# A change to a kernel

A Trainium2 kernel in raw Bass. Each change is traced through the code before it is run; then its result is given, and at the end why.

## The inputs

The reference program's inputs, by name, type and shape:

~~~text
x: float32 [6250, 128]
src: int32 [200000]
dst: int32 [200000]
edge_attr_32: float32 [200000, 32]
L0_gnn_W1: float32 [128, 128]
L0_gnn_b1: float32 [128]
L0_gnn_W2: float32 [128, 128]
L0_gnn_b2: float32 [128]
L1_gnn_W1: float32 [160, 128]
L1_gnn_b1: float32 [128]
L1_gnn_W2: float32 [256, 128]
L1_gnn_b2: float32 [128]
~~~

## The kernel

This version passes the check below. Parts that the changes do not touch are left out, as marked.

~~~python
from contextlib import ExitStack
import concourse.bass as bass
from concourse import mybir
F32 = mybir.dt.float32
BF16 = mybir.dt.bfloat16
F16 = mybir.dt.float16
I32 = mybir.dt.int32
ALU = mybir.AluOpType
ACT = mybir.ActivationFunctionType
AX = mybir.AxisListType
P = 128
N = 6250
E = 200000
D = 128
DE = 32
GB = 4
NG = 13
NB = GB * NG
NP = NB * P
GN = GB * P
TC = 4
CE = TC * P
SLOTS = 8
HALF = SLOTS // 2
NCH = 392
NT = NCH * TC
EP = NT * P
# ... lines 28 to 47 left out
CW = 64
SB = (N + P - 1) // P
RANGES = 16
RT = 34
DT = RANGES * RT
ROW_WORDS = DE + 2
RANGE_ROWS = P * SB
# ... lines 55 to 59 left out
UNIT_TILES = [4, 3] * 7
DU = len(UNIT_TILES)
FIRST_TURN = DT // (SLOTS * TC)
EARLY = 1
PACED = (11, 4)
KEYS = W * SB
# ... lines 66 to 80 left out
def build(nc, t, out):
    with ExitStack() as ctx:
# ... lines 83 to 86 left out
        def sem(name):
            return ctx.enter_context(nc.semaphore(name))
        tables = [nc.dram_tensor(f"table{k}", (NP, D), F32, kind="Internal").ap() for k in range(3)]
# ... lines 90 to 98 left out
        ident, iota, partition, spare_row = consts[:, 0:P], consts[:, P:2 * P], consts[:, 2 * P:2 * P + 1], consts[:, 2 * P + 1:kept]
# ... lines 100 to 112 left out
        edge_w = sb("edge_w", [P, TC, D])
# ... lines 114 to 123 left out
        def carve(columns, dt=F32):
            a = used[0]
            used[0] += columns
            assert used[0] <= SB * STRIP
            return region_a[:, a:a + columns].bitcast(dt)
# ... lines 129 to 132 left out
        hot_lo = carve(HT * P, BF16).rearrange("p (s t n) -> p s t n", s=2, t=HT)
        hot_hi = carve(HT * NB, BF16).rearrange("p (s t n) -> p s t n", s=2, t=HT)
        tile_min = carve(NT, I32)
        tile_max = carve(NT, I32)
        rows_i = carve(CQ * CE, I32)
        part_columns = region_a[:, VB * 2 * P:VB * 3 * P].bitcast(I32)
        assert VB * 5 * P <= SB * STRIP
        split_edges = region_a[:, 0:VB * 2 * P].rearrange("p (v k e) -> p v k e", v=VB, k=2)
        used[0] = 0
        counts = [carve(SB * STRIP // 2, BF16).rearrange("p (h d) -> p h d", h=SB) for _ in range(2)]
        used[0] = 0
        h2 = carve(NP)
        attr = carve(SLOTS * P).rearrange("p (s d) -> p s d", s=SLOTS)
        block_attr = carve(SB * DE)
        landed = carve(SB * ROW_WORDS, I32).rearrange("p (b c) -> p b c", c=ROW_WORDS)
# ... lines 148 to 153 stand in the diff
        x1 = region_b[:, 0:NB * D].rearrange("p (b d) -> p b d", d=D)
        a = SB * P
        blank = region_b[:, a:a + SB * ROW_WORDS].bitcast(I32)
        a += SB * ROW_WORDS
        block_of_edge = region_b[:, a:a + DT // 2].bitcast(BF16)
        a += DT // 2
        edge_src = region_b[:, a:a + DT].bitcast(I32)
        a += DT
        slot_f = [region_b[:, a + j * RANK_BATCH * RT:a + (j + 1) * RANK_BATCH * RT] for j in range(3)]
        assert a + 3 * RANK_BATCH * RT <= NB * PARTS * D // 2
        a = NB * D
        source_hot = [region_b[:, a + j * 512:a + (j + 1) * 512] for j in range(2)]
        target_hot = [region_b[:, a + (2 + j) * 512:a + (3 + j) * 512] for j in range(2)]
        block_msgs = [region_b[:, a + (4 + j) * 512:a + (5 + j) * 512] for j in range(2)]
        attr_turned = [region_b[:, a + 6 * 512 + j * P:a + 6 * 512 + (j + 1) * P] for j in range(2)]
# ... lines 169 to 182 left out
        messages_of = region_c[:, 0:NB * D].rearrange("p (b d) -> p b d", d=D)
# ... lines 184 to 203 left out
        idx = sb("idx", [P, 2, HALF * TC], I32)
# ... lines 205 to 210 left out
        rows = sb("rows", [P, SLOTS, TC * D])
        onehot = sb("onehot", [P, 2, TC, CW])
# ... lines 213 to 229 left out
        def by_node(slots):
            return [a.rearrange("p (b d) -> p b d", d=D) for a in slots]
        normed, tab, own = by_node(pair(0)), by_node(pair(2)), by_node(pair(4))
        feat = pair(6)
        searched_out, greatest = rows_flat[:, 0:NT], rows_flat[:, NT:2 * NT]
        rest = [onehot_x[:], onehot[:].rearrange("p k t n -> p (k t n)").rearrange("p (b d) -> p b d", d=D)]
        ps_sum = [ps("ps_sum0", [P, 512]), ps("ps_sum1", [P, 512])]
        ps_extra = ps("ps_extra", [P, 512])
        ps_pre = [ps("ps_pre0", [P, 512]), ps("ps_pre1", [P, 512])]
        ps_turn = ps("ps_turn", [P, 512])
        ps_node = ps("ps_node", [P, 512])
        ps_feat = ps("ps_feat", [P, 512])
        turn_bank, node_bank, own_bank = [ps_turn, ps_pre[0]], [ps_node, ps_pre[1]], [ps_feat, ps_extra]
        count_banks = [ps_pre[0], ps_pre[1], ps_turn, ps_extra]
        loaded = sem("loaded")
        setup_ready = sem("setup_ready")
# ... lines 246 to 251 stand in the diff
        before_ready = sem("before_ready")
        starts_ready = sem("starts_ready")
        edges_read = sem("edges_read")
        searched = sem("searched")
        tiles_found = sem("tiles_found")
        node_tiles_gathered = sem("node_tiles_gathered")
        per_node_ready = sem("per_node_ready")
# ... lines 259 to 269 left out
        held = dict.fromkeys(("dve", "act", "pool", "sp"), sem("held"))
# ... lines 271 to 293 left out
        C = {k: sem(f"count_{k}") for k in ("hot", "built", "evacuated", "stored_a", "stored_b", "loaded_a", "loaded_b")}
# ... lines 295 to 301 left out
        def gather_sems(name, every=True, apart=HALF):
            gathered = [sem(f"gathered_{s}_{name}") for s in range(SLOTS // apart)]
            return {"every": every, "apart": apart, "gathered": gathered} | {k: sem(f"{k}_{name}") for k in (
# ... lines 305 to 308 left out
        msg_pass = gather_sems("msg", True, 1)
        attr_loaded = [sem("attr_loaded_a"), sem("attr_loaded_b")]
        pre_ready = sem("pre_ready")
        rows_added = sem("rows_added")
        msgs_ready = sem("msgs_ready")
        B = {k: sem(f"block_{k}") for k in ("landed", "prepared", "turned", "spread", "attr", "source", "pre",
# ... lines 315 to 351 left out
        def _(sp):
            sp.dma_start(rows_i[0:CR, :], t["dst_rows"].rearrange("r q e -> r (q e)")).then_inc(rows_loaded, 16)
            sp.dma_start(edge_src, t["src_t"][:, 0:DT]).then_inc(loaded, 16)
# ... lines 355 to 359 left out
            sp.dma_start(msg_w[:], t["L1_gnn_W1"][0:D, :]).then_inc(loaded, 16)
            sp.dma_start(msg_b[:], t["L1_gnn_b1"].rearrange("(a d) -> a d", a=1).to_broadcast([P, D])).then_inc(loaded, 16)
            sp.dma_start(upd_w[:], t["L1_gnn_W2"].rearrange("(k p) d -> p k d", k=2)).then_inc(loaded, 16)
            def load_bias(name):
                sp.dma_start(bias_row[:], t[name].rearrange("(a d) -> a d", a=1).to_broadcast([P, D])).then_inc(bias_loaded, 16)
# ... lines 365 to 369 left out
            sp.dma_start(tile_min, tiles_dram[0:1, :].to_broadcast([P, NT])).then_inc(tiles_moved, 16)
            sp.dma_start(tile_max, tiles_dram[1:2, :].to_broadcast([P, NT])).then_inc(tiles_moved, 16)
# ... lines 372 to 377 left out
            for j in range(TC):
                sp.dma_start(edge_w[DE * j:DE * (j + 1), j, :], t["L1_gnn_W1"][D:D + DE, :]).then_inc(edge_w_loaded, 16)
# ... lines 380 to 385 left out
            def store_table(n):
                table = tables[n].rearrange("(g b p) d -> g p b d", b=GB, p=P)
                for g in range(NG):
                    sp.wait_ge(G["tab"], group(n, g) + 1)
                    sp.dma_start(table[g], messages_of[:, g * GB:(g + 1) * GB] if n == 2 else tab[g % 2]
                                 ).then_inc(tab_stored[g % 2], 16)
            def load_blocks(k):
# ... lines 393 to 426 stand in the diff
                                 ).then_inc(e["idx_" + "ab"[h]], 16)
                for h in range(2):
                    load_indices(turn_at(first, 0), h)
                with sp.Fori(0, turns) as i:
                    for h in range(2):
                        if messages:
                            sp.wait_ge(e["added"], i * SLOTS + HALF * (h + 1))
                            sp.dma_start(attr[:, h * HALF:(h + 1) * HALF],
                                         t["attr_t"][:, bass.ds(turn_at(first, i) * SLOTS + h * HALF, HALF)]
                                         ).then_inc(attr_loaded[h], 16)
                    for h in range(2):
                        for s in range(h * HALF, (h + 1) * HALF, e["apart"]):
                            sp.wait_ge(e["gathered"][s // e["apart"]], (i + 1) * (16 * TC * e["apart"]))
                        load_indices(turn_at(first, i) + 1, h)
                for h in range(2):
                    sp.wait_ge(e["idx_" + "ab"[h]], turns * 16 + 16)
                    sp.sem_inc(held["sp"], 1)
# ... lines 444 to 461 left out
                    flagged = sp.value_load(flag[0:1, 0:1], min_val=0, max_val=1)
                else:
                    with sp.If(flagged < 1):
                        shared(n)
                with sp.If(flagged > 0):
                    full(n)
            sp.wait_ge(dense_done, 2)
# ... lines 469 to 474 stand in the diff
                load_mixed()
            with sp.If(flagged > 0):
                load_edges(msg_pass, 0, TURNS, True)
            rows_out = out.rearrange("(g b p) d -> g p b d", b=GB, p=P)
            for g in range(NG):
                sp.wait_ge(fin["out"], g + 1)
                sp.dma_start(rows_out[g], normed[g % 2]).then_inc(fin[f"stored_{g % 2}"], 16)
# ... lines 482 to 484 left out
        def _(pool):
            def gather_turn(e, n, i):
                for h in range(2):
                    pool.wait_ge(e["idx_" + "ab"[h]], i * 16 + 16)
                    for k in range(HALF * TC):
                        s, j = h * HALF + k // TC, k % TC
                        if j == 0:
                            pool.wait_ge(e["added"], i * SLOTS + s + 1)
                            pool.sem_inc(held["pool"])
                        nc.gpsimd.indirect_dma_start(
                            rows[:, s, j * D:(j + 1) * D], None, tables[n],
                            bass.IndirectOffsetOnAxis(ap=idx[:, h, k:k + 1], axis=0),
                        ).then_inc(e["gathered"][s // e["apart"]], 16)
# ... lines 498 to 503 stand in the diff
            def scatter(r, pace=lambda k: None):
                pool.wait_ge(ranked, r + 1)
                pool.wait_ge(rows_staged[r % 2], 16 * (r // 2 + 1))
                for k in range(RT):
                    if k == RT // 2 and 1 <= r < RANGES - 1:
                        pool.wait_ge(scattered[(r - 1) % 4], ((r - 1) // 4 + 1) * RT * 16)
                        stage(r + 1)
                    pace(k)
                    nc.gpsimd.indirect_dma_start(
                        permuted, bass.IndirectOffsetOnAxis(ap=slot_of_edge[:, r * RT + k:r * RT + k + 1], axis=0),
# ... lines 514 to 524 left out
            with pool.If(mixed < 1):
                tiles = t["dst_rows"].rearrange("r q (t e) -> (r q t) e", e=P)
                for q, blocks in enumerate(SEARCHES):
                    pool.wait_ge(tiles_found, q + 1)
                    for b in blocks:
                        nc.gpsimd.indirect_dma_start(
                            node_tiles[:, b].bitcast(I32), None, tiles,
                            bass.IndirectOffsetOnAxis(ap=tile_of_i[:, b:b + 1], axis=0)).then_inc(node_tiles_gathered, 16)
            pool.wait_ge(blanked, 16 * (RANGES + 1))
            scatter(0)
            pool.wait_ge(starts_moved, 16)
            for b in range(VB):
                nc.gpsimd.indirect_dma_start(
                    visit_start[:, b:b + 1], None, starts_dram,
                    bass.IndirectOffsetOnAxis(ap=visit_plan[:, 0, b:b + 1], axis=0)).then_inc(starts_gathered, 16)
            pool.wait_ge(visit_rows_ready, 1)
            for b in range(VB):
                nc.gpsimd.indirect_dma_start(
                    visit_edges[:, b].rearrange("p k e -> p (k e)"), None, t["edge_rows"],
                    bass.IndirectOffsetOnAxis(ap=visit_row[:, b:b + 1], axis=0)).then_inc(visits_gathered, 16)
            for r in range(1, EARLY):
                scatter(r)
            for n in range(2):
# ... lines 548 to 550 left out
                if n == 0:
# ... lines 552 to 556 left out
                    with pool.If(turns > 1):
                        with pool.Fori(1, turns) as i:
# ... lines 559 to 561 left out
                else:
                    with pool.If(flagged < 1):
                        gather(shared_passes[n], n, pool.value_load(turns_i[0:1, 1:2], min_val=1, max_val=TURNS))
                        for r in range(EARLY + PACED[0], RANGES):
                            scatter(r, lambda k: beside_strips((r - EARLY - PACED[0]) * RT + k))
                with pool.If(flagged > 0):
                    gather(full_passes[n], n, TURNS)
                    if n:
                        for r in range(EARLY + PACED[0], RANGES):
# ... lines 571 to 577 stand in the diff
        def _(pe):
            mm = nc.tensor.matmul
            pe.wait_ge(loaded, 16 * N_LOADS)
            pe.wait_ge(setup_ready, 1)
            mixed = mixed_of(pe)
            with pe.If(mixed > 0):
                mm(ps_node[:, 0:NB], zero_bf[:], zero_bf[:, 0:NB], start=True, stop=False, skip_group_check=True)
                pe.sem_inc(hist_used, 2)
                with pe.Fori(0, HSTEPS) as i:
                    for s in range(2):
                        pe.wait_ge(lo_ready, i * 2 + s + 1)
                        pe.wait_ge(hi_ready, i * 2 + s + 1)
                        for j in range(HT):
                            last = mm(ps_node[:, 0:NB], hot_lo[:, s, j], hot_hi[:, s, j], start=False, stop=False,
                                      skip_group_check=True)
                        last.then_inc(hist_used, 1)
# ... lines 594 to 596 left out
                mm(ps_turn[:, 0:NB], above, count[:], start=True, stop=True).then_inc(before_ready, 1)
                mm(ps_feat[:, 0:NB], ones[:], count[:], start=True, stop=True).then_inc(before_ready, 1)
            rank_banks = [ps_pre[0], ps_pre[1], ps_turn, ps_feat]
            def sum_ranks(r):
                pe.wait_ge(rank_hot, r + 1)
                for c, (t0, t1) in enumerate(TILE_GROUPS):
# ... lines 603 to 606 left out
                    mm(out_cols, minus_upto[:], tile_first(block_hot[r % 2])[:, t0:t1], start=False, stop=True).then_inc(rank_summed, 1)
# ... lines 608 to 610 left out
            nc.tensor.transpose(ps_sum[0][0:NB, 0:P], starts[:, 0], ident).then_inc(starts_turned, 1)
            for r in range(RANKS_BEFORE_STARTS, RANKS_BEFORE_STARTS + 2):
                sum_ranks(r)
            with pe.If(mixed < 1):
                pe.wait_ge(per_node_ready, 1)
                nc.tensor.transpose(ps_sum[1][:, 0:SB], per_node[:], ident[0:SB, 0:SB]).then_inc(per_node_turned, 1)
            for r in range(RANKS_BEFORE_STARTS + 2, RANGES):
                sum_ranks(r)
            def turn(to, of):
                for b in range(GB):
                    last = nc.tensor.transpose(to[:, b * P:(b + 1) * P], of(b), ident)
                return last
            def node_phase(n):
                def turned(g):
# ... lines 625 to 629 left out
                    turn(turn_bank[g % 2], lambda b: normed[g % 2][:, b]).then_inc(G["turned"], 1)
                def products(g):
# ... lines 632 to 636 left out
                    for b in range(GB):
                        last = mm(node_bank[g % 2][:, b * D:(b + 1) * D], feat[g % 2][:, b * P:(b + 1) * P], w, start=True, stop=True)
                    last.then_inc(G["products"], 1)
                def own_turned(g):
# ... lines 641 to 644 left out
                    turn(own_bank[g % 2], lambda b: own[g % 2][:, b]).then_inc(G["own_turned"], 1)
                def back(g):
                    if g >= 2:
                        pe.wait_ge(G["x1"], g - 1)
                    turn(own_bank[g % 2], lambda b: agg[:, g * GN + b * P:g * GN + (b + 1) * P]).then_inc(G["back"], 1)
# ... lines 650 to 665 left out
            def sum_chunk(e, i, s, lhs):
                c = i * SLOTS + s
                if e["every"]:
                    more = pe.value_load(chunk_window[0:1, 1, bass.ds(c, 1)], min_val=0, max_val=NP // CW)
                    with pe.If(more > 0):
                        a = pe.value_load(chunk_window[0:1, 2, bass.ds(c, 1)], min_val=0, max_val=NCH * (NP // CW))
                        with pe.Fori(0, more) as k:
                            pe.wait_ge(e["x_onehot"], a + k + 2)
                            pe.wait_ge(e["x_added"], a + k + 1)
                            for j in range(TC):
                                last = mm(ps_extra[:, 0:CW], lhs[:, j * D:(j + 1) * D], onehot_x[:, j, 0:CW], start=(j == 0), stop=(j == TC - 1))
                            last.then_inc(e["x_summed"], 1)
                pe.wait_ge(e["added"], c + 7)
                pe.wait_ge(e["onehot"], c + 1)
                for j in range(TC):
                    last = mm(ps_sum[s % 2][:, 0:CW], lhs[:, j * D:(j + 1) * D], onehot[:, s % 2, j, 0:CW], start=(j == 0), stop=(j == TC - 1))
# ... lines 682 to 702 left out
            def build_window(w):
# ... lines 704 to 706 left out
                for at in range(first, end):
                    u, j = at // UNIT, at % UNIT
                    if j == 0:
                        pe.wait_ge(C["hot"], u + 1)
# ... lines 711 to 726 left out
            def shared(n):
# ... lines 728 to 757 left out
                else:
                    for k in range(STRIPS):
                        use, buf = k // 2, k % 2
                        if use:
                            pe.wait_ge(C["loaded_" + "ab"[buf]], use * 16)
# ... lines 763 to 778 left out
            for b in range(VB):
                if b >= 2:
                    pe.wait_ge(visits_copied, b - 1)
                for k in range(2):
                    last = nc.tensor.transpose(ps_sum[b % 2][:, k * P:(k + 1) * P], split_edges[:, b, k], ident)
                last.then_inc(visits_turned, 1)
# ... lines 785 to 787 left out
            mm(ps_turn[0:1, 0:P], found[:, 0:1], ident, start=True, stop=True).then_inc(most_turned, 1)
            mm(ps_extra[0:1, 0:1], found[:, 3:4], ones[:, 0:1], start=True, stop=True).then_inc(most_turned, 1)
            pe.wait_ge(flag_ready, 2)
            flagged = pe.value_load(flag[0:1, 0:1], min_val=0, max_val=1)
            with pe.If(flagged > 0):
                full(0)
            node_phase(1)
            with pe.If(flagged < 1):
                shared(1)
            with pe.If(flagged > 0):
                full(1)
            def messages_mixed():
                e = msg_pass
                banks = [ps_node, ps_feat]
                pe.sem_inc(e["summed"], 2)
                pe.sem_inc(B["pre"], 2)
                pe.sem_inc(B["summed"], 2)
                def products_of(k, c):
                    s = c % SLOTS
                    if s % HALF == 0:
                        pe.wait_ge(attr_loaded[s // HALF], (k * 2 + c // SLOTS) * 16 + 16)
                    pe.wait_ge(rows_added, k * (2 * SLOTS) + c + 1)
                    mm(ps_pre[s % 2][:], attr[:, s], edge_w[:].rearrange("p j d -> p (j d)"), start=True, stop=True).then_inc(pre_ready, 1)
                def sums_of(k, c):
                    pe.wait_ge(msgs_ready, k * (2 * SLOTS) + c + 1)
                    pe.wait_ge(e["added"], k * (2 * SLOTS) + c + 7)
                    pe.wait_ge(e["onehot"], k * (2 * SLOTS) + c + 1)
                    for j in range(TC):
                        last = mm(ps_sum[c % 2][:, 0:CW], rows[:, c % SLOTS, j * D:(j + 1) * D], onehot[:, c % 2, j, 0:CW],
                                  start=(j == 0), stop=(j == TC - 1))
                    last.then_inc(e["summed"], 1)
                def spread(k, u):
# ... lines 820 to 827 stand in the diff
                        last = mm(ps_turn[:, j * P:(j + 1) * P], block_lo[:, b0 + j:b0 + j + 1].to_broadcast([P, P]), ident_bf[:],
                                  start=True, stop=True)
                    last.then_inc(B["spread"], 1)
                def block_products(k, u):
                    b0, n = unit_tiles(u)
                    pe.wait_ge(B["attr"], k * DU + u + 1)
                    mm(banks[u % 2][:, 0:n * D], attr_turned[u % 2][0:n * DE, :], edge_w[0:n * DE, 0:n].rearrange("p j d -> p (j d)"),
                       start=True, stop=False, skip_group_check=True)
                    pe.wait_ge(B["source"], k * DU + u + 2)
                    for j in range(n):
                        last = mm(banks[u % 2][:, j * D:(j + 1) * D], source_hot[u % 2][:, j * P:(j + 1) * P], messages_of[:, b0 + j],
                                  start=False, stop=(j == n - 1), skip_group_check=True)
                    last.then_inc(B["pre"], 1)
                def block_sums(k, u):
                    b0, n = unit_tiles(u)
                    pe.wait_ge(B["msgs"], k * DU + u + 3)
                    pe.wait_ge(B["target"], k * DU + u + 1)
                    if u == 0:
                        pe.wait_ge(B["added"], k + 1)
                    for j in range(n):
# ... lines 848 to 865 stand in the diff
                messages_mixed()
            with pe.If(flagged > 0):
                pe.sem_inc(msg_pass["summed"], 2)
                with pe.Fori(0, TURNS) as i:
                    edge_turn(msg_pass, i, True)
            for g in range(NG):
                pe.wait_ge(fin["free"], max(g, 1))
                for b in range(GB):
                    mm(node_bank[g % 2][:, b * D:(b + 1) * D], h2[:, g * GN + b * P:g * GN + (b + 1) * P], upd_w[:, 0],
                       start=True, stop=True)
                for b in range(GB):
                    last = mm(own_bank[g % 2][:, b * D:(b + 1) * D], agg[:, g * GN + b * P:g * GN + (b + 1) * P], upd_w[:, 1],
                              start=True, stop=True)
                last.then_inc(fin["multiplied"], 1)
        @block.scalar
        def _(act):
            def hold(s, value):
                act.wait_ge(s, value)
                act.sem_inc(held["act"], 1)
# ... lines 885 to 893 left out
            def node_phase(n):
# ... lines 895 to 898 left out
                def features(g):
# ... lines 900 to 908 left out
                    if n == 2:
                        nc.scalar.activation(h2[:, g * GN:(g + 1) * GN], turn_bank[g % 2][:], ACT.Relu).then_inc(G["h2"], 1)
                def part(g, j):
# ... lines 912 to 917 left out
                    nc.scalar.activation(parts[:, g * GB:(g + 1) * GB, j], of, ACT.Copy).then_inc(G["part"], 1)
                def own_columns(g):
                    hold(G["own_turned"], group(n, g) + 1)
                    nc.scalar.activation(agg[:, g * GN:(g + 1) * GN], own_bank[g % 2][:], ACT.Copy).then_inc(G["own"], 1)
# ... lines 922 to 955 left out
            def strip_begins(strip):
                if strip >= 2:
                    act.wait_ge(applied[strip % 2], strip // 2)
                    act.wait_ge(C["stored_" + "ab"[strip % 2]], strip // 2 * 16)
                    act.sem_inc(held["act"], 1)
            def strip_ends(strip):
                act.wait_ge(C["evacuated"], strip * SW + (SW + BANKS))
                act.dma_start(counts_dram[strip], counts[strip % 2].rearrange("p h d -> p (h d)")
                              ).then_inc(C["stored_" + "ab"[strip % 2]], 16)
            def shared(n):
# ... lines 966 to 969 left out
                else:
                    act.wait_ge(C["stored_a"], 8 * STRIPS)
                    act.wait_ge(C["stored_b"], 8 * STRIPS)
                    with act.Fori(1, STRIPS // 2) as use:
                        for buf in range(2):
                            strip = ((use - 1) * 2 + buf).with_bounds(min_val=0, max_val=STRIPS - 3 + buf)
                            act.wait_ge(applied[buf], use + STRIPS // 2)
                            act.dma_start(counts[buf].rearrange("p h d -> p (h d)"),
                                          counts_dram[bass.ds(strip, 1)].rearrange("a p c -> (a p) c")
                                          ).then_inc(C["loaded_" + "ab"[buf]], 16)
            act.wait_ge(blanked, 16 * (RANGES + 1))
            node_phase(0)
            shared(0)
            act.wait_ge(flag_ready, 2)
            flagged = act.value_load(flag[0:1, 0:1], min_val=0, max_val=1)
            node_phase(1)
            with act.If(flagged < 1):
                shared(1)
            act.wait_ge(x_loaded, 32)
            node_phase(2)
            act.wait_ge(G["h2"], NG)
            def messages_mixed():
                banks = [ps_node, ps_feat]
                act.sem_inc(B["msgs"], 2)
                def message(k, c):
                    act.wait_ge(rows_added, k * (2 * SLOTS) + c + 3)
                    nc.scalar.activation(rows[:, c % SLOTS], rows[:, c % SLOTS], ACT.Relu).then_inc(msgs_ready, 1)
                def take_attr(k, u):
# ... lines 998 to 1017 stand in the diff
                e = msg_pass
                with act.Fori(0, TURNS) as i:
                    for s in range(SLOTS):
                        act.wait_ge(rows_added, i * SLOTS + s + 3)
                        nc.scalar.activation(rows[:, s], rows[:, s], ACT.Relu).then_inc(msgs_ready, 1)
                act.wait_ge(e["added"], SLOTS + NCH)
            with act.If(flagged < 1):
# ... lines 1025 to 1028 left out
        def _(dve):
# ... lines 1030 to 1035 left out
            def hold(s, value):
                dve.wait_ge(s, value)
                dve.sem_inc(held["dve"], 1)
            v.memset(edge_w[:], 0.0).then_inc(dve_did, 1)
# ... lines 1040 to 1082 left out
            def slots_of(last):
                rank, slot, over = slot_f
                first = last + 1 - RANK_BATCH
                dve.wait_ge(rank_taken, (last + 1) * len(TILE_GROUPS))
# ... lines 1087 to 1233 left out
            def mean_and_variance(a, n, g):
# ... lines 1235 to 1240 left out
                for b in range(GB):
                    last = v.bn_aggr(moments[:, g % 2, b], stats[:, b])
                last.then_inc(G["moments"], 1)
            def normalise(a, n, g):
# ... lines 1245 to 1251 left out
                for b in range(GB):
                    last = v.tensor_scalar(normed[g % 2][:, b], a[:, g * GN + b * P:g * GN + (b + 1) * P],
                                           moments[:, g % 2, b, 0:1], rstd[:, g % 2, b:b + 1], ALU.subtract, ALU.mult)
                last.then_inc(G["normed"], 1)
            def node_phase(n):
                def add_x(g):
                    dve.wait_ge(G["back"], g + 1)
                    for b in range(GB):
                        cols = slice(g * GN + b * P, g * GN + (b + 1) * P)
                        last = v.scalar_tensor_tensor(out=region_b[:, cols], in0=own_bank[g % 2][:, b * P:(b + 1) * P],
# ... lines 1262 to 1280 left out
                def add_bias(g):
# ... lines 1282 to 1284 left out
                    for b in range(GB):
                        last = v.scalar_tensor_tensor(out=own[g % 2][:, b], in0=bias_row[:], scalar=root[:, g * GB + b:g * GB + b + 1],
# ... lines 1287 to 1327 left out
            def edge_turn(e, i, first, messages=False):
                bases = [None] * SLOTS
                if not e["every"]:
                    _, bases = nc.values_load_multi_w_load_instructions(
                        chunk_window[0:1, 0, bass.ds(turn_at(first, i) * SLOTS, SLOTS)], engines=[mybir.EngineType.DVE],
                        min_val=0, max_val=NP - P)
                def hot(s):
                    at = turn_at(first, i) * SLOTS + s
                    if e["every"]:
                        bases[s] = dve.value_load(chunk_window[0:1, 0, bass.ds(at, 1)], min_val=0, max_val=NP - P)
                    v.tensor_tensor(onehot[:, s % 2, :, 0:CW], iota[:, None, 0:CW].to_broadcast([P, TC, CW]),
                                    dst_rel[:, bass.ds(at * TC, TC)].unsqueeze(2).to_broadcast([P, TC, CW]),
                                    ALU.is_equal).then_inc(e["onehot"], 1)
                    if messages:
                        add_products(s, i * SLOTS + s, (i + 1) * (16 * TC))
                def add(s):
                    c = i * SLOTS + s
                    at = turn_at(first, i) * SLOTS + s
                    if e["every"]:
                        more = dve.value_load(chunk_window[0:1, 1, bass.ds(at, 1)], min_val=0, max_val=NP // CW)
                        with dve.If(more > 0):
                            a = dve.value_load(chunk_window[0:1, 2, bass.ds(at, 1)], min_val=0, max_val=NCH * (NP // CW))
                            v.tensor_copy(iota_x[:], iota)
                            dve.drain()
                            with dve.Fori(0, more) as k:
                                v.tensor_scalar(iota_x[:], iota_x[:], float(CW), None, ALU.add)
                                dve.drain()
                                v.tensor_tensor(onehot_x[:, :, 0:CW], iota_x[:, None, 0:CW].to_broadcast([P, TC, CW]),
                                                dst_rel[:, bass.ds(at * TC, TC)].unsqueeze(2).to_broadcast([P, TC, CW]),
                                                ALU.is_equal).then_inc(e["x_onehot"], 1)
                                dve.wait_ge(e["x_summed"], a + k + 1)
                                w = agg[:, bass.ds((bases[s] + k * CW + CW).with_bounds(min_val=0, max_val=NP - CW), CW)]
                                v.tensor_tensor(w, w, ps_extra[:, 0:CW], ALU.add).then_inc(e["x_added"], 1)
                                dve.drain()
                    dve.wait_ge(e["summed"], c + 3)
                    dve.wait_ge(e["added"], c + SLOTS)
                    w = agg[:, bass.ds(bases[s], CW)]
                    v.tensor_tensor(w, w, ps_sum[s % 2][:, 0:CW], ALU.add).then_inc(e["added"], 1)
# ... lines 1366 to 1370 left out
            def add_products(s, c, landed_at):
                dve.wait_ge(pre_ready, c + 1)
                dve.wait_ge(msg_pass["gathered"][s], landed_at)
                v.tensor_tensor(rows[:, s], rows[:, s], ps_pre[s % 2][:], ALU.add).then_inc(rows_added, 1)
            def start_pass(e):
                dve.sem_inc(e["added"], SLOTS)
# ... lines 1377 to 1474 left out
            for b in range(VB):
                dve.wait_ge(visits_turned, b + 1)
                v.tensor_copy(visit_lo[:, b * P:(b + 1) * P], ps_sum[b % 2][:, 0:P])
                v.tensor_copy(visit_keys[:, b * P:(b + 1) * P], ps_sum[b % 2][:, P:2 * P]).then_inc(visits_copied, 1)
# ... lines 1479 to 1498 left out
            def messages_mixed():
                e = msg_pass
                dve.sem_inc(e["added"], SLOTS)
                dve.sem_inc(B["source"], 1)
                dve.sem_inc(B["added"], 1)
                def prepare(k):
                    dve.wait_ge(B["landed"], k * 16 + 16)
                    v.tensor_single_scalar(block_lo_i, landed[:, :, DE], P - 1, ALU.bitwise_and)
                    v.tensor_tensor(block_dst, landed[:, :, DE + 1], range_base[:, bass.ds(k, 1)].to_broadcast([P, SB]), ALU.subtract)
                    v.tensor_copy(block_attr.rearrange("p (b c) -> p b c", c=DE), landed[:, :, 0:DE].bitcast(F32))
                    dve.drain()
                    v.tensor_copy(block_lo[:, 0:SB], block_lo_i)
                    dve.drain()
                    dve.sem_inc(B["prepared"], 1)
                def hot(k, c):
                    v.tensor_tensor(onehot[:, c % 2, :, 0:CW], iota[:, None, 0:CW].to_broadcast([P, TC, CW]),
                                    dst_rel[:, bass.ds((k * (2 * SLOTS) + (FIRST_TURN * SLOTS + c)) * TC, TC)
                                            ].unsqueeze(2).to_broadcast([P, TC, CW]), ALU.is_equal).then_inc(e["onehot"], 1)
                def add(k, c, base):
                    dve.wait_ge(e["summed"], k * (2 * SLOTS) + c + 3)
                    dve.wait_ge(e["added"], k * (2 * SLOTS) + c + SLOTS)
                    w = agg[:, bass.ds(base, CW)]
                    v.tensor_tensor(w, w, ps_sum[c % 2][:, 0:CW], ALU.add).then_inc(e["added"], 1)
                def source(k, u):
                    n = unit_tiles(u)[1] * P
                    dve.wait_ge(B["spread"], k * DU + u + 1)
                    dve.wait_ge(B["pre"], k * DU + u + 1)
                    v.tensor_scalar(source_hot[u % 2][:, 0:n], ps_turn[:, 0:n], partition, None, ALU.is_equal).then_inc(B["source"], 1)
                def target(k, u):
                    b0, n = unit_tiles(u)
                    dve.wait_ge(B["summed"], k * DU + u + 1)
# ... lines 1530 to 1562 stand in the diff
                messages_mixed()
            with dve.If(flagged > 0):
                start_pass(msg_pass)
                with dve.Fori(0, TURNS) as i:
                    edge_turn(msg_pass, i, 0, True)
                dve.wait_ge(msg_pass["added"], NCH + SLOTS)
            dve.wait_ge(bias_loaded, 48)
            dve.sem_inc(fin["free"], 1)
            for g in range(NG):
                rows_of, sums, t_ = node_bank[g % 2], own_bank[g % 2], tab[g % 2]
                dve.wait_ge(fin["multiplied"], g + 1)
                v.tensor_tensor(t_, sums[:].rearrange("p (b d) -> p b d", b=GB),
                                inv_count[:, g * GB:(g + 1) * GB].unsqueeze(2).to_broadcast([P, GB, D]), ALU.mult).then_inc(fin["steps"], 1)
# ... lines 1576 to 1579 left out
                v.tensor_tensor(t_, t_, bias_row[:, None, :].to_broadcast([P, GB, D]), ALU.add).then_inc(fin["steps"], 1)
# ... lines 1581 to 1585 left out
def kernel(**inputs):
# ... lines 1587 to 1596 left out
    attr = np.zeros((EP, DE), np.float32)
# ... lines 1598 to 1608 left out
    constants = np.concatenate([np.eye(P), np.tile(np.arange(P), (P, 1)), np.arange(P)[:, None],
                                RANGES * RANGE_ROWS + np.arange(P * RT).reshape(P, RT), np.tile(np.arange(KEYS), (P, 1)),
# ... lines 1611 to 1630 left out
~~~

## The check

Each version is built for the chip and then run in the instruction-level simulator with its race detector on. The run must end, and the outputs must be finite and agree with the reference within bounds. A version can fail by a data race, a semaphore race, a deadlock, NaN or inf, wrong values, a read of memory that it has not written, or a refusal by the build. The simulator fills memory that was never written with NaN and refuses most reads of bytes that still belong to an earlier tile.

## Change 1, to the kernel above

~~~diff
--- before.py
+++ after.py
@@ -148,6 +148,7 @@
         block_lo_i = carve(SB, I32)
         block_dst = carve(SB)
         block_lo = carve((SB + 1) // 2, BF16)
+        message_rows = carve(NT - DT, I32)
         parts = region_b[:].bitcast(BF16).rearrange("p (h k d) -> p h k d", h=NB, k=PARTS)
         visit_edges = region_a[:, VB * 3 * P:VB * 5 * P].bitcast(I32).rearrange("p (v k e) -> p v k e", v=VB, k=2)
         node_tiles = region_b[:, 0:SB * P].rearrange("p (b e) -> p b e", b=SB)
@@ -246,6 +247,7 @@
         edge_w_loaded = sem("edge_w_loaded")
         rows_loaded = sem("rows_loaded")
         x_loaded = sem("x_loaded")
+        message_rows_loaded = sem("message_rows_loaded")
         rows_reduced = sem("rows_reduced")
         tiles_moved = sem("tiles_moved")
         count_copied = sem("count_copied")
@@ -393,34 +395,27 @@
                 sp.dma_start(landed, permuted[bass.ds(k * RANGE_ROWS, RANGE_ROWS), :].rearrange("(p b) c -> p b c", p=P)
                              ).then_inc(B["landed"], 16)
             def load_mixed():
-                e = msg_pass
-                def load_indices(turn, h):
-                    sp.dma_start(idx[:, h], t["src_t"][:, bass.ds(turn * (SLOTS * TC) + h * HALF * TC, HALF * TC)]
-                                 ).then_inc(e["idx_" + "ab"[h]], 16)
+                def load_attributes(turn, h):
+                    sp.dma_start(attr[:, h * HALF:(h + 1) * HALF],
+                                 t["attr_t"][:, bass.ds((turn + FIRST_TURN) * SLOTS + h * HALF, HALF)]).then_inc(attr_loaded[h], 16)
+                def load_range(k, last):
+                    for half_turn in range(2):
+                        if last and half_turn:
+                            continue
+                        if half_turn == 0 and not last:
+                            sp.wait_ge(B["prepared"], k + 1)
+                            load_blocks(k + 1)
+                        for h in range(2):
+                            sp.wait_ge(rows_added, k * (2 * SLOTS) + (half_turn * SLOTS + HALF * h + HALF + 2))
+                            load_attributes(k * 2 + (half_turn + 1), h)
                 for j in range(4):
                     sp.wait_ge(scattered[j], RANGES // 4 * RT * 16)
                 load_blocks(0)
                 for h in range(2):
-                    load_indices(FIRST_TURN, h)
-                with sp.Fori(0, RANGES) as k:
-                    for half_turn in range(2):
-                        i = k * 2 + half_turn
-                        for h in range(2):
-                            sp.wait_ge(e["added"], i * SLOTS + HALF * (h + 1))
-                            sp.dma_start(attr[:, h * HALF:(h + 1) * HALF],
-                                         t["attr_t"][:, bass.ds((i + FIRST_TURN) * SLOTS + h * HALF, HALF)]
-                                         ).then_inc(attr_loaded[h], 16)
-                        if half_turn == 0:
-                            sp.wait_ge(B["prepared"], k + 1)
-                            load_blocks(k + 1)
-                        for h in range(2):
-                            for s in range(h * HALF, (h + 1) * HALF):
-                                sp.wait_ge(e["gathered"][s], (i + 1) * (16 * TC))
-                            load_indices(i + (FIRST_TURN + 1), h)
-                sp.wait_ge(B["landed"], 16 * (RANGES + 1))
-                for h in range(2):
-                    sp.wait_ge(e["idx_" + "ab"[h]], 2 * RANGES * 16 + 16)
-                    sp.sem_inc(held["sp"], 1)
+                    load_attributes(0, h)
+                with sp.Fori(0, RANGES - 1) as k:
+                    load_range(k, False)
+                load_range(RANGES - 1, True)
             def load_edges(e, first, turns, messages=False):
                 def load_indices(at, h):
                     sp.dma_start(idx[:, h], t["src_t"][:, bass.ds(at * (SLOTS * TC) + h * HALF * TC, HALF * TC)]
@@ -469,6 +464,7 @@
             sp.wait_ge(C["stored_a"], 8 * STRIPS)
             sp.wait_ge(C["stored_b"], 8 * STRIPS)
             sp.dma_start(h2, t["x_nodes"].rearrange("p b d -> p (b d)")).then_inc(x_loaded, 16)
+            sp.dma_start(message_rows, t["src_t"][:, DT:NT]).then_inc(message_rows_loaded, 16)
             store_table(2)
             tables_stored(sp, 2)
             with sp.If(flagged < 1):
@@ -498,6 +494,25 @@
             def gather(e, n, turns):
                 with pool.Fori(0, turns) as i:
                     gather_turn(e, n, i)
+            def gather_messages():
+                e = msg_pass
+                pool.wait_ge(message_rows_loaded, 16)
+                for c in range(2 * RANGES * SLOTS):
+                    s = c % SLOTS
+                    for j in range(TC):
+                        if j == 0:
+                            pool.wait_ge(e["added"], c + 1)
+                            pool.sem_inc(held["pool"])
+                        if j == 1 and c >= 6:
+                            pool.wait_ge(rows_added, c - 2)
+                            pool.sem_inc(held["pool"])
+                        if j == 2 and c >= 6:
+                            pool.wait_ge(pre_ready, c - 3)
+                            pool.sem_inc(held["pool"])
+                        nc.gpsimd.indirect_dma_start(
+                            rows[:, s, j * D:(j + 1) * D], None, tables[2],
+                            bass.IndirectOffsetOnAxis(ap=message_rows[:, c * TC + j:c * TC + j + 1], axis=0),
+                        ).then_inc(e["gathered"][s], 16)
             def stage(r):
                 pool.dma_start(edge_rows_of[:, r % 2], t["edge_cols"][:, r * RT:(r + 1) * RT].rearrange("p t c -> p (t c)")
                                ).then_inc(rows_staged[r % 2], 16)
@@ -571,7 +586,7 @@
                             scatter(r)
             tables_stored(pool, 2)
             with pool.If(flagged < 1):
-                gather(msg_pass, 2, 2 * RANGES)
+                gather_messages()
             with pool.If(flagged > 0):
                 gather(msg_pass, 2, TURNS)
         @block.tensor
@@ -820,8 +835,7 @@
                     b0, n = unit_tiles(u)
                     if u == 0:
                         pe.wait_ge(B["prepared"], k + 1)
-                    pe.wait_ge(B["msgs"], k * DU + u + 1)
-                    nc.tensor.transpose(banks[u % 2][0:n * DE, 0:P], block_attr[:, b0 * DE:(b0 + n) * DE], ident
+                    nc.tensor.transpose(ps_sum[u % 2][0:n * DE, P:2 * P], block_attr[:, b0 * DE:(b0 + n) * DE], ident
                                         ).then_inc(B["turned"], 1)
                     pe.wait_ge(B["source"], k * DU + u + 1)
                     for j in range(n):
@@ -848,18 +862,22 @@
                         last = mm(ps_extra[:, 0:P], block_msgs[u % 2][:, j * D:(j + 1) * D], target_hot[u % 2][:, j * P:(j + 1) * P],
                                   start=(u == 0 and j == 0), stop=(u == DU - 1 and j == n - 1))
                     last.then_inc(B["summed"], 1)
-                with pe.Fori(0, RANGES) as k:
+                def range_of(k, last):
                     for c in range(2 * SLOTS):
-                        products_of(k, c)
+                        if not last or c + 2 < 2 * SLOTS:
+                            products_of(k, c + 2)
                         if c < DU:
                             spread(k, c)
-                        if c:
-                            sums_of(k, c - 1)
+                        sums_of(k, c)
                         if 1 <= c <= DU:
                             block_products(k, c - 1)
                         if 2 <= c:
                             block_sums(k, c - 2)
-                    sums_of(k, 2 * SLOTS - 1)
+                products_of(0, 0)
+                products_of(0, 1)
+                with pe.Fori(0, RANGES - 1) as k:
+                    range_of(k, False)
+                range_of(RANGES - 1, True)
             node_phase(2)
             pe.wait_ge(edge_w_loaded, 16 * TC)
             with pe.If(flagged < 1):
@@ -998,20 +1016,25 @@
                     n = unit_tiles(u)[1]
                     act.wait_ge(B["turned"], k * DU + u + 1)
                     act.wait_ge(B["pre"], k * DU + u + 1)
-                    nc.scalar.activation(attr_turned[u % 2][0:n * DE, :], banks[u % 2][0:n * DE, 0:P], ACT.Copy
+                    nc.scalar.activation(attr_turned[u % 2][0:n * DE, :], ps_sum[u % 2][0:n * DE, P:2 * P], ACT.Copy
                                          ).then_inc(B["attr"], 1)
                 def block_message(k, u):
                     n = unit_tiles(u)[1]
                     act.wait_ge(B["pre"], k * DU + u + 3)
                     act.wait_ge(B["summed"], k * DU + u + 1)
                     nc.scalar.activation(block_msgs[u % 2][:, 0:n * D], banks[u % 2][:, 0:n * D], ACT.Relu).then_inc(B["msgs"], 1)
-                with act.Fori(0, RANGES) as k:
+                def range_of(k, last):
                     for c in range(2 * SLOTS):
-                        message(k, c)
+                        if not last or c + 1 < 2 * SLOTS:
+                            message(k, c + 1)
                         if c < DU:
                             take_attr(k, c)
                         if 1 <= c <= DU:
                             block_message(k, c - 1)
+                message(0, 0)
+                with act.Fori(0, RANGES - 1) as k:
+                    range_of(k, False)
+                range_of(RANGES - 1, True)
                 act.wait_ge(msg_pass["added"], SLOTS + 2 * RANGES * SLOTS)
                 act.wait_ge(B["added"], RANGES + 1)
             def messages_full():
@@ -1530,33 +1553,43 @@
                     v.tensor_tensor(target_hot[u % 2][:, 0:n * P].rearrange("p (j n) -> p j n", n=P),
                                     iota[:, None, :].to_broadcast([P, n, P]),
                                     block_dst[:, b0:b0 + n].unsqueeze(2).to_broadcast([P, n, P]), ALU.is_equal).then_inc(B["target"], 1)
-                prepare(0)
-                with dve.Fori(0, RANGES) as k:
+                def products_in(k, c):
+                    add_products(c % SLOTS, k * (2 * SLOTS) + c, (k * 2 + c // SLOTS + 1) * (16 * TC))
+                def range_of(k, last):
                     for c in range(2 * SLOTS):
+                        if c < DU:
+                            source(k, c)
+                        if c % SLOTS:
+                            add(k, c - 1, bases[c - 1 - below_c])
+                        if not last or c + 1 < 2 * SLOTS:
+                            hot(k, c + 1)
+                        if 1 <= c <= DU:
+                            target(k, c - 1)
+                        if not last or c + 2 < 2 * SLOTS:
+                            products_in(k, c + 2)
+                        if c == DU and not last:
+                            dve.wait_ge(B["target"], k * DU + DU)
+                            prepare(k + 1)
+                        if c % SLOTS == SLOTS - 1:
+                            add(k, c, bases[c - below_c])
                         if c % SLOTS == 0:
                             _, bases = nc.values_load_multi_w_load_instructions(
                                 chunk_window[0:1, 0, bass.ds(k * (2 * SLOTS) + (FIRST_TURN * SLOTS + c), SLOTS)],
                                 engines=[mybir.EngineType.DVE], min_val=0, max_val=NP - P)
                             below_c = c
-                        hot(k, c)
-                        add_products(c % SLOTS, k * (2 * SLOTS) + c, (k * 2 + c // SLOTS + 1) * (16 * TC))
-                        if c < DU:
-                            source(k, c)
-                        if c % SLOTS:
-                            add(k, c - 1, bases[c - 1 - below_c])
-                        if 1 <= c <= DU:
-                            target(k, c - 1)
-                        if c == 2 * SLOTS - 1:
-                            dve.wait_ge(B["target"], k * DU + DU)
-                            prepare(k + 1)
-                        if c % SLOTS == SLOTS - 1:
-                            add(k, c, bases[c - below_c])
                     base = dve.value_load(range_base[0:1, bass.ds(k, 1)], min_val=0, max_val=NP - P)
                     dve.wait_ge(B["summed"], k * DU + DU + 2)
                     dve.wait_ge(e["added"], k * (2 * SLOTS) + 3 * SLOTS)
                     w = agg[:, bass.ds(base, P)]
                     v.tensor_tensor(w, w, ps_extra[:, 0:P], ALU.add).then_inc(B["added"], 1)
                     dve.drain()
+                prepare(0)
+                hot(0, 0)
+                products_in(0, 0)
+                products_in(0, 1)
+                with dve.Fori(0, RANGES - 1) as k:
+                    range_of(k, False)
+                range_of(RANGES - 1, True)
                 dve.wait_ge(e["added"], 2 * RANGES * SLOTS + SLOTS)
             dve.sem_inc(rows_added, 2)
             with dve.If(flagged < 1):
~~~

### Trace

1. Hunks in diff order.
   - `message_rows = carve(NT - DT, I32)`: new columns of region_a.
   - New semaphore `message_rows_loaded`.
   - `load_mixed`: index loads go; `attr` reloads wait on `rows_added`, not `added`; the last range is peeled off.
   - SP: a DMA fills `message_rows`.
   - Pool: `gather_messages` unrolls 256 chunks over `rows` with offsets from `message_rows`, and is called in place of `gather`.
   - PE `spread`: the transpose goes to `ps_sum[u % 2][.., P:2 * P]` and the `B["msgs"]` wait is removed.
   - PE `range_of`: products run two chunks ahead.
   - ACT: `take_attr` reads `ps_sum`; messages run one ahead.
   - DVE: products two ahead, one-hots one ahead, bases loaded at the end of the trip.

2. Do the counts of `message_rows` match? NT = 392·4 = 1568 and DT = 16·34 = 544, so 1024 columns. Pool uses c·4+j up to 255·4+3 = 1023. The carves printed here are 6656+1024+1568+1666+49+49+25 = 11037 words, then 12061. The limit `SB * STRIP` needs a constant that is left out, and the total cannot be formed.

3. Who writes `message_rows` before the gather? SP's DMA adds 16 to `message_rows_loaded`, and Pool opens with `pool.wait_ge(message_rows_loaded, 16)`. The Trainium skill's DMA page says the full 16 means all the data has landed. That closes the read.

4. Can Pool overwrite a live `rows` slot? Chunk c waits `added >= c+1`. DVE seeds `added` with 8, so that means chunk c-8 has been added; its sums, the last reader of the slot, are complete. For c = 8 the wait is 9, chunk 0 added. Chunks 0 to 7 pass on the seed. Closed.

5. Does `attr` reload early? `rows_added` is seeded with 2 by `dve.sem_inc(rows_added, 2)`. For k=0, half 0, h=0 the wait is 0+4+2 = 6: chunks 0 to 3 are added, so products 0 to 3 have read `attr[0:4]`. The reload is turn 1. PE's `products_of(0, 8)` waits (0+1)·16+16 = 32 on `attr_loaded[0]`, and the second 16 comes only from that reload. For the last range only half 0 is run, loading turn 31, the final one. Closed.

6. Are the run-ahead products paced? `products_of(k, c)` waits `rows_added >= c+1`, chunk c-2 added, which empties `ps_pre[c % 2]`. `products_in(k, 16)` gives slot 0, count 16k+16 and landing (2k+3)·64, the next range's first turn. `products_in(0,0)` and `(0,1)` in the prologue meet PE's two prologue products. At trip 0 PE's product 2 waits 3, after DVE's chunk 0. ACT's `message(0,0)` needs 3 as well. No cycle appears in the first trip: PE `spread(0)` needs `prepared` 1 and source seed 1, and DVE `source(0)` then needs `spread` 1.

7. DVE order: bases are loaded at the end of trips 0 and 8; trip 1 uses `bases[0]`, trip 7 uses `bases[6]` and `bases[7]`, trip 9 uses `bases[0]` of the second load. `hot(k, c+1)` rewrites the half last read by sums c-1, and `add(c-1)` with `summed >= c+2` precedes it (at c = 8 it ran in trip 7). Closed.

8. `prepare(k+1)` at c = 14 rewrites `block_attr` and `block_lo`. `source(13)` at c = 13 waited `spread` 14k+14, so all transposes and spreads are done. Its `block_dst` is read by `target`, awaited just before. Closed.

9. The removed `B["msgs"]` wait guarded `banks`. `block_products(u)` at trip u+1 writes `banks[u % 2]`; `block_sums(u-2)` at trip u waited `msgs >= u+1`, seed 2, so message u-2 has read the bank. Closed for `banks`.

10. Is the transpose's new home free? `ps_sum[u % 2]` is one 512-float bank. `sums_of` writes columns 0:64, the transpose columns 128:256, on partitions 0 to 95 or 0 to 127. Bytes are disjoint and the bank and quadrants are the same. The Trainium skill's PSUM page says two different engines on one bank and quadrant collide even at disjoint columns, so ordering by bytes is not enough.

11. Trip c = 4, k = 0, on PE: product 6, transpose u=4 into `ps_sum[0]` with `B["turned"]`, spread, then `sums_of(4)`, which writes `ps_sum[0]`. ACT's `take_attr(4)` reads `ps_sum[0][.., P:2*P]` once `turned` is 5. Does `sums_of(4)` wait for that read? Its waits are `msgs_ready` 5 (message 4, issued by ACT in trip 3), `added` 11 (chunk 2) and `onehot` 5. The spread between waits only `B["source"]` 5, which is source 3. The wait on `B["attr"]` 5 is in `block_products(4)`, at trip 5, later in PE's queue. Nothing orders ACT's read against PE's matmul write of the same bank.

12. The other direction: transpose u=4 against DVE's `add(2)`, which reads `ps_sum[0]` columns 0:64. PE before the transpose has waited `added` 10 (in `sums_of(3)`, chunks 0 and 1), `rows_added` 7 (chunk 4, from DVE trip 2) and `target` 2 in `block_sums(1)` (DVE trip 2). `add(2)` runs in DVE trip 3, after all of these. So the transpose can write while DVE reads. The wait that would cover it, `added` 11, stands in `sums_of(4)` after the transpose.

13. Could another path close step 11? `take_attr(4)` follows `message(5)`, which needs `rows_added` 8, and produces only `attr`. No semaphore that `sums_of(4)` awaits descends from it. The pair recurs for every u in 0 to 13; the second recurs wherever the add trails the transpose.

14. Do values suffer besides? `sums_of` starts with `start=True`, which by the same page clears bits over the bank and not data, so the transposed columns keep their bytes; nothing accumulates there. Values would hold if no collision occurred.

15. Ranking: no deadlock, wrong index or unwritten read follows from the printed lines. At least two unordered same-bank pairs exist on every range, PE's sums against ACT's `take_attr` and PE's transpose against DVE's `add`. A race detector that treats a PSUM bank as one resource is expected to report the first; only one that compares bytes alone would let the version pass. The forecast is a PSUM bank conflict.

Verdict before the run: it fails with a data race (chance of passing: 23 in 100).

### Result

The version failed with a data race.

~~~text
PsumBankConflict: PSUM bank conflict (core 0): PE WRITE(ps_turn) and the earlier Activation READ(ps_turn) both use PSUM bank 5, partitions 0-31, and nothing orders them: the earlier instruction is Activation instruction #1046 and engine PE is only synchronized with Activation instructions through #1045.
Prior Instruction I-26450 : ACT Activation out=[dt.float32@region_a_set+6144:[[12544, 128], [1, 512]]] in=[dt.float32@ps_turn_set:[[512, 128], [1, 512]], 0, 1, 0] func=ActivationFunctionType.Relu  update:S[node_h2]++1
Current Instruction I-21860 :  PE Matmult wait:S[block_source]>=R[PE_tmp_21857] out=[dt.float32@ps_turn_set:[[512, 128], [1, 128]]] in=[dt.bfloat16@ident_bf_set:[[128, 128], [1, 128]], dt.bfloat16@region_a_set+22024:[[25088, 128], [0, 128]]] start_tensor_calc=True stop_tensor_calc=True tile_size=(128, 128) tile_position=(0, 0) 
~~~

## Trying a fix

PE's `spread` writes `ps_turn`, bank 5, while Activation instruction #1046, the Relu with `S[node_h2]++1`, reads it; PE is synchronized only through #1045. NG is 13, so `node_phase(2)` ends with group 12 in `turn_bank[0]`, which is `ps_turn`. ACT seeds `B["msgs"]` with 2 only after `act.wait_ge(G["h2"], NG)`. The change removed the `B["msgs"]` wait from `spread`; the remaining `B["source"]` wait is met by DVE's seed and does not follow #1046. A repair must put that order before the first spread. The same hunk moved the transpose to `ps_sum`, where steps 11 and 12 leave two bank pairs open. Restoring the wait, with the transpose and `take_attr` on `banks[u % 2]`, cures all three: no read of `ps_sum` by ACT remains, and message u-2 has emptied the bank.

~~~diff
--- before.py
+++ after.py
@@ -836,5 +836,6 @@
                     if u == 0:
                         pe.wait_ge(B["prepared"], k + 1)
-                    nc.tensor.transpose(ps_sum[u % 2][0:n * DE, P:2 * P], block_attr[:, b0 * DE:(b0 + n) * DE], ident
+                    pe.wait_ge(B["msgs"], k * DU + u + 1)
+                    nc.tensor.transpose(banks[u % 2][0:n * DE, 0:P], block_attr[:, b0 * DE:(b0 + n) * DE], ident
                                         ).then_inc(B["turned"], 1)
                     pe.wait_ge(B["source"], k * DU + u + 1)
@@ -1017,5 +1018,5 @@
                     act.wait_ge(B["turned"], k * DU + u + 1)
                     act.wait_ge(B["pre"], k * DU + u + 1)
-                    nc.scalar.activation(attr_turned[u % 2][0:n * DE, :], ps_sum[u % 2][0:n * DE, P:2 * P], ACT.Copy
+                    nc.scalar.activation(attr_turned[u % 2][0:n * DE, :], banks[u % 2][0:n * DE, 0:P], ACT.Copy
                                          ).then_inc(B["attr"], 1)
                 def block_message(k, u):
~~~

The first wait passes only after ACT's seed, hence after #1046. Later, `msgs` u+1 means message u-2 has read the bank, and `block_products(u)` waits for `attr` u+1 before overwriting it. The new wait could deadlock, but message u-2 is issued in ACT trip u-1 and needs `pre` from PE trip u-1, before this spread. The run-ahead products, messages and additions stay. The remaining risk is a later fault in the reordered loops that the first stop hid. Chance of passing: 85 in 100.

The patched version passed the check.

The run confirms that the three changed lines together leave no conflict that the check reports; it did not test the wait alone, which orders the reported pair, or the move off `ps_sum` alone, and the patched version was not run on a chip. The patch cures the fault. It gives up the new transpose bank, so transpose u again follows message u-2; the run-ahead stays. "the remaining `B["source"]` wait" omits `B["prepared"]` at u = 0, which DVE also meets.

## Why change 1 failed

Deciding rule, from the message and the Trainium skill's PSUM page: two engines on one bank and quadrant must be ordered. Before the change, the first `B["msgs"]` wait gave that order by way of ACT's seed. The page says an overlap on trn2 raises `PSUM_COLLISION` and spoils reads, so on a chip the results can be wrong; whether the two would overlap in time was not run.

The trace in hindsight. The outcome was reached by another cause. Step 11 decided it, on `ps_sum`; the run named `ps_turn`. Step 15's "expected to report the first" is false: the reported write stands before `sums_of(0)` in PE's trip 0. Its claim that only a comparison of bytes alone would let the version pass is false too: the write covers columns 0 to 127 of `ps_turn` and the read columns 0 to 511. For the same reason step 14's "Values would hold if no collision occurred" is false, since the write may land before the read. Step 9 asked about the removed wait only for `banks`, and never asked what its seed ordered.

The pairs of steps 11 and 12 recount as unordered in the printed lines, but no run reported them. The patched version lacks both: its transposes and `take_attr` use `banks[u % 2]`.

The two reported accesses share bytes as well as a bank, so the result does not settle how the detector treats disjoint bytes of one bank. Step 2 left the fit open; its 12061 words lie under the row step of 12544 that the message shows for `region_a_set`, and the build was not refused.

To carry over. When a change removes a wait at the start of a new phase, trace what its first trip and its seed increment order, including the last accesses by other engines, in the previous phase, to every PSUM bank that the following instructions touch.
